# A change to a kernel

A Trainium2 kernel in raw Bass. Each change is traced through the code before it is run; then its result is given, and at the end why.

## The inputs

From the reference program:

~~~python
kernel_name = 'mk_adaln_attn_ffn_d1_seqx_r4_05c4d5'
~~~

The reference program's inputs, by name, type and shape:

~~~text
x: float32 [2, 1024, 256]
cond_1024: float32 [2, 256]
L0_cond_gate_w: float32 [768, 4]
L0_cond_gate_b: float32 [4]
L0_cond_time_w: float32 [256, 8]
L0_cond_time_b: float32 [8]
L0_cond_ew1: float32 [4, 256, 1024]
L0_cond_eb1: float32 [4, 1024]
L0_cond_ew2: float32 [4, 1024, 256]
L0_cond_eb2: float32 [4, 256]
L0_cond_sw1: float32 [256, 1024]
L0_cond_sb1: float32 [1024]
L0_cond_sw2: float32 [1024, 256]
L0_cond_sb2: float32 [256]
L0_attn_w_qkv: float32 [768, 256]
L0_attn_w_proj: float32 [256, 256]
L0_cond2_conv_b: float32 [256]
L0_cond2_Wp: float32 [256, 128]
L0_cond2_bp: float32 [128]
L0_cond2_Ws: float32 [256, 64]
L0_cond2_bs: float32 [64]
L0_cond2_A_log: float32 [64]
L0_cond2_dt_log: float32 [64]
L0_cond2_Wo: float32 [64, 256]
L0_cond2_bo: float32 [256]
L0_ffn_Wr: float32 [256, 8]
L0_ffn_br: float32 [8]
L0_ffn_W1: float32 [8, 256, 1024]
L0_ffn_W2: float32 [8, 1024, 256]
~~~

## The kernel

This version passes the check below. Parts that the changes do not touch are left out, as marked.

~~~python
from contextlib import ExitStack
import concourse.bass as bass
from concourse import mybir
F32 = mybir.dt.float32
F32R = mybir.dt.float32r
BF16 = mybir.dt.bfloat16
I32 = mybir.dt.int32
ALU = mybir.AluOpType
ACT = mybir.ActivationFunctionType
AX = mybir.AxisListType.X
P = 128
NB, L, C = 2, 1024, 256
CK = C // P
T = NB * L
LT = L // P
TT = T // P
FF = 1024
FC = FF // P
NE, TOPK = 4, 2
STEPS = NB * (1 + TOPK)
QUADS = STEPS * FC // 4
# ... lines 22 to 27 left out
RE = 8
NO_TOKEN = 2.0 * T
TILES = (T - RE) // P + RE
TW = TILES + TILES % 2
# ... lines 32 to 40 left out
def layer_kernel(nc, a, out):
    with ExitStack() as ctx:
        def sem(name):
            return ctx.enter_context(nc.semaphore(name))
# ... lines 45 to 47 left out
        cursor = [base]
        def sb(name, shape, dt, at=None):
            size = 1
            for s in shape[1:]:
                size *= s
            size *= 2 if dt == BF16 else 4
            if at is None:
                at = cursor
            off = at[0]
            at[0] = off + -(-size // 32) * 32
# ... lines 58 to 65 stand in the diff
        time_rows = sb("time_rows", [P, CK, 2 * NE], F32)
        gate_bias = sb("gate_bias", [NB, NE], F32)
        time_bias = sb("time_bias", [NB, 2 * NE], F32)
        eb2_col = sb("eb2_col", [P, CK, NE], F32)
        sb2_col = sb("sb2_col", [P, CK], F32)
        b1_col = sb("b1_col", [P, STEPS * FC], F32)
# ... lines 72 to 77 left out
        wo_sb = sb("wo_sb", [P, NB, C], F32)
        bo_col = sb("bo_col", [P, CK], F32)
        wr_sb = sb("wr_sb", [P, CK, RE], F32)
        br_row = sb("br_row", [P, RE], F32)
# ... lines 82 to 84 left out
        iota_e = sb("iota_e", [P, RE], F32)
        iota_tok = sb("iota_tok", [P, TT], F32)
        token1 = sb("token1", [P, TT], F32)
        iota_start = sb("iota_start", [P, TW + 1], F32)
        iota_lane = sb("iota_lane", [P, P], F32)
        iota_tile = sb("iota_tile", [P, TILES], F32)
# ... lines 91 to 102 left out
        route = sb("route", [P, TT, RE], F32)
        prob = sb("prob", [P, TT], F32)
        v_inv2 = sb("v_inv2", [P, TT, H], F32)
        token_s = sb("token_s", [P, TILES], I32)
        act_warm = sb("act_warm", [1, 1], F32)
        prob_s = sb("prob_s", [P, TILES], F32)
        tile_i = sb("tile_i", [P, TILES], I32)
        stage = cursor[0]
        at = [stage]
        qk_tm = [sb(f"qk_tm{b}", [P, LT, 2 * C], F32, at) for b in range(NB)]
# ... lines 113 to 119 left out
        raw2 = [sb(f"raw2_{i}", [P, 2, C], F32, at) for i in range(2)]
        w1h = [sb(f"w1h_{i}", [P, CK, P], F32R, at) for i in range(4)]
        w1l = [sb(f"w1l_{i}", [P, CK, P], F32R, at) for i in range(4)]
        w2h = [sb(f"w2h_{i}", [P, C], F32R, at) for i in range(4)]
        w2l = [sb(f"w2l_{i}", [P, C], F32R, at) for i in range(4)]
# ... lines 125 to 131 left out
        wq_h = sb("wq_h", [P, CK, 3 * C], F32R, at)
        wq_l = sb("wq_l", [P, CK, 3 * C], F32R, at)
        qkv_raw = sb("qkv_raw", [P, 3 * CK, C], F32, [stage])
        proj_raw = sb("proj_raw", [P, CK, C], F32, [stage + 8192])
        at = [x_at[0]]
# ... lines 137 to 139 left out
        at = [y_at]
        square = [sb(f"square_{i}", [P, 2, 3 * C], F32, at) for i in range(2)]
# ... lines 142 to 144 left out
        at = [after_x]
# ... lines 146 to 154 left out
        at = [wq_at]
        y_r = sb("y_r", [P, LT, HG], F32, at)
        y_d = sb("y_d", [P, LT, HG], F32, at)
        ctx_tm = sb("ctx_tm", [P, TT, C], F32, at)
# ... lines 159 to 161 left out
        top = base + ARENA - RE * WE
        w_all = sb("w_all", [P, RE, CK * FF + FC * C], F32, [top])
        spare = (base + ARENA - after_b) // WE
        at = [stage]
# ... lines 166 to 173 left out
        x3_tm = sb("x3_tm", [P, TT, C], F32, [stage + 16384])
        rt = [sb(f"rt_{i}", [P, TT, RE], F32, at) for i in range(9)]
        onehot = rt[2]
        rk = [sb(f"rk_{i}", [P, RE, TT], F32, at) for i in range(2)]
        re = [sb(f"re_{i}", [P, RE], F32, at) for i in range(4)]
        tl = sb("tl", [P, TILES, RE], F32, at)
        tf = sb("tf", [P, TILES], F32, at)
        sl = sb("sl", [P, TT], F32, at)
        past = sb("past", [P, TT, TW + 1], F32, at)
        in_tile = sb("in_tile", [P, TT, TW], F32, at)
        tile_of = sb("tile_of", [P, TT], F32, at)
        lane = sb("lane", [P, TT], F32, at)
        tile_hot = sb("tile_hot", [P, TT, 3, TW], F32R, at)
        prob_hi = sb("prob_hi", [P, TT], F32R, at)
        prob_lo = sb("prob_lo", [P, TT], F32, at)
        no_token = sb("no_token", [P, TILES], F32, at)
        token_f = sb("token_f", [P, TILES], F32, at)
        lane_hot = sb("lane_hot", [P, TT, P], F32R, [stage + 32768])
        under_route = -(-(at[0] - top) // WE)
# ... lines 193 to 201 stand in the diff
        def bank(i):
            return psum[:, i, :]
        def x2_bank(w):
            return bank((2, 3, 6, 7)[w % 4])
        parts_d = nc.dram_tensor("parts_d", [NB, 4, 3, P, L], BF16).ap()
        x3_d = nc.dram_tensor("x3_d", [T, C], F32).ap()
        x2_d = nc.dram_tensor("x2_d", [T, C], F32).ap()
# ... lines 209 to 230 left out
        act_passed = sem("act_passed")
# ... lines 232 to 290 left out
        x3_turned = sem("x3_turned")
        x3_out = sem("x3_out")
# ... lines 293 to 298 left out
        slots_done = sem("slots_done")
        lanes_made = sem("lanes_made")
        tokens_made = sem("tokens_made")
        tokens_known = sem("tokens_known")
        x3_stored = sem("x3_stored")
# ... lines 304 to 316 stand in the diff
        x2s_in = [sem(f"x2s_in{i}") for i in range(2)]
        out_stored = [sem(f"out_stored{i}") for i in range(2)]
        def wide(ap, axis, n):
            v = ap.unsqueeze(axis)
            shape = list(v.shape)
            shape[axis] = n
            return v.to_broadcast(shape)
        def after(eng, s, value):
            if not isinstance(value, int) or value > 0:
                eng.wait_ge(s, value)
        CONSTS = 6
        col = lambda ap: ap.rearrange("(k p) -> p k", p=P)
        half = [slice(N * b, N * b + N) for b in range(NB)]
# ... lines 330 to 333 left out
                       (wr_sb[:], a["Wr"].rearrange("(k p) e -> p k e", p=P)),
                       (br_row[:], a["br"].partition_broadcast(P))]
        for b in range(NB):
            late_consts += [(wo_sb[half[b], b, :], a["Wo"]), (bp_b[half[b], :], one(a["bp"][0:N])),
# ... lines 338 to 343 stand in the diff
                return units + [("qk", 0)]
            if isinstance(g, int) and g == 1:
                return (units[:8] + [("qk", 1)] + units[8:12] + [("qk", 2)] + units[12:17] + [("turn", 0)]
                        + units[17:27] + [("qk", 3)] + units[27:])
            return units[:16] + [("turn", 0)] + units[16:]
# ... lines 349 to 352 left out
        def _(sp):
            for b in range(NB):
                sp.dma_start(x_tm[:, b * LT:(b + 1) * LT, :],
# ... lines 356 to 359 left out
            def load_pair(s, i, k):
                n = 4 * s + 2 * i + k
                after(sp, w_split, 2 * n - 2)
# ... lines 363 to 365 left out
                else:
                    e = chosen[s]
                    w1 = a["ew1"][bass.ds(e, 1), :, :].rearrange("e c f -> (e c) f")
                    w2 = a["ew2"][bass.ds(e, 1), :, :].rearrange("e f c -> (e f) c")
                sp.dma_start(raw1[k][:], w1.rearrange("(k p) f -> p k f", p=P)[:, :, bass.ds(f0, 2 * P)])\
                    .then_inc(raw_in[k], 16)
                sp.dma_start(raw2[k][:], w2.rearrange("(f p) c -> p f c", p=P)[:, bass.ds(f0 // P, 2), :])\
# ... lines 373 to 378 left out
            sp.dma_start(b1_col[:, 0:FC], col(a["sb1"]),
                         allow_slow_non_contiguous=True).then_inc(b1_in, 16)
            for dst, src in ((eb2_col[:, 0, :], a["eb2"][:, 0:P].rearrange("e p -> p e")),
                             (eb2_col[:, 1, :], a["eb2"][:, P:C].rearrange("e p -> p e")),
                             (sb2_col[:], col(a["sb2"]))):
                sp.dma_start(dst, src, allow_slow_non_contiguous=True).then_inc(bias_in, 16)
            for s in range(STEPS):
                if s == 1:
# ... lines 387 to 390 left out
                    for s1 in range(1, STEPS):
                        src = a["sb1"]
                        if s1 % 3:
                            b, k = s1 // 3, s1 % 3 - 1
                            chosen[s1] = sp.value_load(expert_i[0:1, b, k:k + 1], min_val=0, max_val=NE - 1)
                            src = a["eb1"][bass.ds(chosen[s1], 1), :].rearrange("e f -> (e f)")
                        sp.dma_start(b1_col[:, s1 * FC:(s1 + 1) * FC], col(src),
# ... lines 398 to 404 left out
            def load_stacks(g):
                b, hg = g // (H // HG), g % (H // HG)
                cq = hg // 2
                r = slice(HG * D * (hg % 2), HG * D * (hg % 2) + HG * D)
# ... lines 409 to 418 left out
            def load_expert(e):
                at_e = w_all[:, RE - 1 - e, :]
                sp.dma_start(at_e[:, 0:CK * FF].rearrange("p (k f) -> p k f", k=CK),
                             a["W1"][e].rearrange("(k p) f -> p k f", p=P)).then_inc(expert_in[e], 16)
                sp.dma_start(at_e[:, CK * FF:].rearrange("p (f c) -> p f c", f=FC),
                             a["W2"][e].rearrange("(f p) c -> p f c", p=P)).then_inc(expert_in[e], 16)
            sp.wait_ge(unit_done, 2 * FC * STEPS)
# ... lines 426 to 434 left out
            for b in range(NB):
                sp.wait_ge(x2_done, (b + 1) * LT // 2)
                sp.dma_start(x2_d[b * L:(b + 1) * L, :].rearrange("(i p) c -> p i c", p=P),
                             x_tm[:, b * LT:(b + 1) * LT, :]).then_inc(x2_stored, 16)
# ... lines 439 to 442 left out
            for b in range(NB):
                sp.wait_ge(x3_out, (b + 1) * LT // 2)
# ... lines 445 to 447 left out
            for i in range(2):
                sp.wait_ge(xs_in[i], 16)
            sp.wait_ge(x2s_in[0], 16)
            for e in range(RE - under_route, RE):
                load_expert(e)
            sp.wait_ge(x2_stored, 16 * NB)
            for i in range(2):
                sp.wait_ge(out_stored[i], 16 * ((TILES + 1 - i) // 2))
        @block.gpsimd
        def _(pool):
            steps = [0]
            def link(ins):
                steps[0] += 1
                ins.then_inc(pool_step, 1)
                pool.wait_ge(pool_step, steps[0])
# ... lines 463 to 494 left out
            def split_quad(q):
                for k in range(4):
# ... lines 497 to 501 left out
                    pool.sem_inc(pool_passed, 1)
# ... lines 503 to 535 left out
            for i in range(2):
                pool.memset(xs[i][:], 0.0)
                pool.memset(x2s[i][:], 0.0).then_inc(rows_base, 1)
            pool.wait_ge(rows_base, 2)
            pool.wait_ge(tokens_known, 1)
            pool.wait_ge(x2_stored, 16 * NB)
# ... lines 542 to 556 left out
            for s in range(TILES):
# ... lines 558 to 561 left out
                pool.wait_ge(fo_out, s + 1)
                pool.indirect_dma_start(out=out_rows,
                                        out_offset=bass.IndirectOffsetOnAxis(ap=token_s[:, s:s + 1], axis=0),
                                        in_=fo[s % 2][:], in_offset=None,
                                        bounds_check=T - 1, oob_is_err=False).then_inc(out_stored[s % 2], 16)
        @block.scalar
        def _(act):
# ... lines 569 to 575 left out
            def hi_parts(m):
# ... lines 577 to 585 left out
                act.copy(dst, src).then_inc(hi_out, 1)
# ... lines 587 to 594 left out
            def gelu_quad(q, between=None, turns_from=None):
                for k in range(8):
# ... lines 597 to 601 left out
                    act.sem_inc(act_passed, 1)
                    act.activation(hid[k % 4][:], bank(k % 4), ACT.Gelu_apprx_tanh,
                                   bias=b1_col[:, bass.ds(4 * q + k // 2, 1)]).then_inc(gelu_done, 1)
# ... lines 605 to 608 left out
            def qkv_to_sbuf(b):
                for i in range(LT):
                    act.wait_ge(qkv_made, b * LT + i + 1)
                    act.copy(qk_tm[b][:, i, :], bank(2 * i % 4))
                    act.copy(v_tm[:, b * LT + i, :], bank((2 * i + 1) % 4)[:, 0:C]).then_inc(qkv_out, 1)
            def y_out(b):
                act.wait_ge(unit_done, (b + 1) * 2 * 3 * FC)
# ... lines 616 to 643 left out
            def second_part(w):
                act.wait_ge(rest1, w + 1)
                act.copy(parts[w // 2 % 2][:, 1, 512 * (w % 2):512 * (w % 2) + 512], rest[:, w % 2, :])\
# ... lines 647 to 656 left out
            with act.Fori(QB + 4, QUADS) as q:
# ... lines 658 to 660 left out
            def exps(g):
                for u in range(HG * LT):
# ... lines 663 to 665 left out
                    if j == 0:
                        after(act, av_done, LT * g + mt - 1)
                    act.activation(pexp[mt % 2][:, j, :].rearrange("p (h n) -> p h n", h=2),
                                   psum[:, 2 * r:2 * r + 2, :], ACT.Exp, scale=D ** -0.5)\
                        .then_inc(exp_done, 1)
                    if isinstance(g, int) and g == 0 and u == 19:
# ... lines 672 to 676 left out
            with act.Fori(2, GROUPS) as g:
                exps(g)
            act.wait_ge(late_in, 16 * LATE)
            def ctx_to_sbuf(w):
                act.wait_ge(ctx_turned, w + 1)
                after(act, proj_made, w - 1)
                act.copy(ctxT[w % 2][:].rearrange("p i k n -> p (i k n)"), bank(w % 2))\
                    .then_inc(ctxT_out, 1)
            def x2_to_sbuf(w):
                c, s = w % 2, slice(512 * (w // 2), 512 * (w // 2) + 512)
# ... lines 687 to 689 left out
                act.copy(x2T[:, c, s], x2_bank(w)).then_inc(x2T_out, 1)
# ... lines 691 to 701 left out
            for n in range(2):
                c = slice(512 * n, 512 * n + 512)
# ... lines 704 to 707 left out
            for n in range(2):
                c = slice(512 * n, 512 * n + 512)
                act.wait_ge(soft_exp, n + 1)
                act.activation(gate_e[:, c], gate_e[:, c], ACT.Ln, bias=1.0).then_inc(soft_log, 1)
            for n in range(2):
                c = slice(512 * n, 512 * n + 512)
# ... lines 714 to 718 left out
                act.activation(x3T[:, c, b * L + 512 * n:b * L + 512 * n + 512], bank(w % 4), ACT.Identity,
                               bias=bo_col[:, c:c + 1]).then_inc(x3T_out, 1)
            act.wait_ge(logits_out, 1)
            act.activation(route[:], route[:], ACT.Sigmoid).then_inc(route_done, 1)
            for w in range(TT // 2):
# ... lines 724 to 747 stand in the diff
                n = [0]
                def link(ins, *also):
                    n[0] += 1
                    ins.then_inc(s, 1)
                    dve.wait_ge(s, n[0])
                return link
            def stt(out, in0, scalar, in1, op0, op1):
                return dve.scalar_tensor_tensor(out=out, in0=in0, scalar=scalar, in1=in1, op0=op0, op1=op1)
            def lo_part(m):
                dve.wait_ge(hi_out, m + 1)
                src = bank(m if m < 8 else m - 7)
                if m < 8:
                    c = slice(512 * (m // 2 % 2), 512 * (m // 2 % 2) + 512)
# ... lines 761 to 766 left out
                dve.tensor_tensor(dst, src, hi.bitcast(F32), ALU.subtract).then_inc(lo_out, 1)
# ... lines 768 to 794 left out
            dve.tensor_scalar(gs[:, 5, 0:NE], gs[:, 4, 0:NE], gsc[:, 0:1], None, ALU.subtract)\
# ... lines 796 to 800 left out
            for k in range(TOPK):
# ... lines 802 to 804 left out
                link(stt(gs[:, 11, 0:NE], gs[:, 11, 0:NE], -8.0, iota_e[0:NB, 0:NE], ALU.mult, ALU.add))
# ... lines 806 to 808 left out
                if k == 0:
                    link(stt(gs[:, 10, 0:NE], gs[:, 8, 0:NE], -2.0, left, ALU.mult, ALU.add))
# ... lines 811 to 815 left out
            stt(gs[:, 5, 4:8], gs[:, 9, 0:NE], gs[:, 5, 1:2], gs[:, 10, 0:NE], ALU.mult, ALU.add)\
# ... lines 817 to 822 left out
            for q in range(2):
                for r, left_out in ((0, 2.0), (1, 1.0)):
                    stt(by_pass[:, :, 1:3, q, r], picked[:, :, 2:4], left_out, picked[:, :, 0:2],
# ... lines 826 to 897 left out
            def take_rest(w):
                dve.wait_ge(part1, w + 1)
                after(dve, part3, w - 1)
                dve.tensor_tensor(rest[:, w % 2, :], bank(0 if w % 2 else 2),
                                  parts[w // 2 % 2][:, 0, 512 * (w % 2):512 * (w % 2) + 512],
                                  ALU.subtract).then_inc(rest1, 1)
            def third_part(w):
                dve.wait_ge(part2, w + 1)
                c = slice(512 * (w % 2), 512 * (w % 2) + 512)
                dve.tensor_tensor(parts[w // 2 % 2][:, 2, c], rest[:, w % 2, :], parts[w // 2 % 2][:, 1, c],
                                  ALU.subtract).then_inc(part3, 1)
# ... lines 909 to 925 left out
            def first_part(k):
# ... lines 927 to 933 left out
                dve.tensor_tensor(rest[:], src, p1, ALU.subtract).then_inc(turned_b_read, 1)
            def other_parts(k):
# ... lines 936 to 938 left out
                dve.tensor_tensor(p3, rest[:], p2, ALU.subtract).then_inc(part3, 1)
            def take_output(g):
                dve.wait_ge(av_done, LT * (g + 1))
                after(dve, y_turned, g)
                dve.tensor_copy(yT[:].rearrange("p (h n) -> p h n", h=2), psum[:, 6:8, :]).then_inc(yT_out, 1)
            def finish_group(b, hg):
# ... lines 945 to 963 left out
                dve.tensor_tensor(ctx_tm[:, bass.ds(b * LT, LT), bass.ds(hg * HG * D, HG * D)].rearrange(
                    "p i (j d) -> p i j d", d=D), y_tm[:], y_dot[:], ALU.subtract).then_inc(ctx_done, 1)
# ... lines 966 to 1005 left out
            for n in range(2):
                c = slice(512 * n, 512 * n + 512)
                dve.wait_ge(seq_made, n + 1)
                link(dve.tensor_scalar(seq_u[:, c], bank(2 + n), bs_col[:, 0:1], None, ALU.add))
            for n in range(2):
                c = slice(512 * n, 512 * n + 512)
                dve.wait_ge(seq_made, n + 3)
                link(dve.tensor_scalar(gate_b[:, c], bank(n), bp_b[:, 0:1], None, ALU.add))
                stt(gate_e[:, c], gate_b[:, c], -1.0, gate_b[:, c], ALU.mult, ALU.min).then_inc(neg_abs, 1)
            dve.wait_ge(decay_e, 2)
            link(stt(decay[:, 4:6], decay[:, 0:2], 0.0, decay[:, 2:4], ALU.max, ALU.add))
            link(dve.tensor_tensor(decay[:, 6:7], decay[:, 4:5], decay[:, 5:6], ALU.mult))
            link(dve.tensor_scalar(decay[:, 6:7], decay[:, 6:7], -1.0, 1.0, ALU.mult, ALU.add))
            for n in range(2):
                c = slice(512 * n, 512 * n + 512)
                dve.wait_ge(soft_log, n + 1)
                link(stt(gate_b[:, c], gate_b[:, c], 0.0, gate_e[:, c], ALU.max, ALU.add))
                link(stt(gate_b[:, c], gate_b[:, c], decay[:, 5:6], seq_u[:, c], ALU.mult, ALU.mult))
# ... lines 1024 to 1029 left out
            dve.tensor_tensor(route[:], bank(7)[:, 0:TT * RE].rearrange("p (i e) -> p i e", e=RE),
# ... lines 1031 to 1033 left out
            link(dve.tensor_tensor(rt[0][:], route[:], wide(prob[:], 2, RE), ALU.is_equal))
            link(stt(rt[1][:], rt[0][:], -float(RE), wide(iota_e[:], 1, TT), ALU.mult, ALU.add))
            link(dve.tensor_reduce(sl[:], rt[1][:], AX, ALU.min))
            stt(onehot[:], wide(iota_e[:], 1, TT), -float(RE), wide(sl[:], 2, RE), ALU.add, ALU.is_equal)\
                .then_inc(onehot_done, 1)
            link(dve.tensor_copy(prob_hi[:], prob[:]))
            link(dve.tensor_tensor(prob_lo[:], prob[:], prob_hi[:].bitcast(F32), ALU.subtract))
            dve.wait_ge(ranks_made, 1)
            within = bank(0)[:, 0:TT * RE].rearrange("p (i e) -> p i e", e=RE)
            link(dve.tensor_copy(rt[3][:].rearrange("p i e -> p (i e)"), bank(1)[:, 0:TT * RE]))
            total, k, step = rt[3], 3, 1
            while step < TT:
                src, dst = rt[k], rt[k + 1]
                dve.tensor_copy(dst[:, 0:step, :], src[:, 0:step, :])
                link(dve.tensor_tensor(dst[:, step:, :], src[:, step:, :], src[:, 0:TT - step, :], ALU.add))
                k, step = k + 1, 2 * step
            running = rt[k]
            link(dve.tensor_tensor(rt[0][:], running[:], total[:], ALU.subtract))
            link(dve.tensor_tensor(rt[1][:], within, rt[0][:], ALU.add))
            link(dve.tensor_tensor(rk[0][:], wide(running[:, TT - 1, :], 2, TT), wide(iota_tok[:], 1, RE),
# ... lines 1054 to 1056 left out
            link(dve.tensor_tensor_scan(re[2][:], ones[:, 0:RE], re[1][:], 0.0, ALU.mult, ALU.add))
            link(dve.tensor_tensor(re[3][:], re[2][:], re[1][:], ALU.subtract))
            link(stt(rt[8][:], wide(re[3][:], 1, TT), float(P), rt[1][:], ALU.mult, ALU.add))
            link(dve.tensor_tensor(rt[0][:], rt[8][:], onehot[:], ALU.mult))
            link(dve.tensor_reduce(sl[:], rt[0][:], AX, ALU.add))
            link(dve.tensor_tensor(past[:], wide(sl[:], 2, TW + 1), wide(iota_start[:], 1, TT), ALU.is_ge))
            dve.tensor_reduce(tile_of[:], past[:, :, 1:TW], AX, ALU.add)
            link(dve.tensor_tensor(in_tile[:], past[:, :, 0:TW], past[:, :, 1:], ALU.subtract))
            link(stt(lane[:], tile_of[:], -float(P), sl[:], ALU.mult, ALU.add))
            dve.tensor_tensor(tile_hot[:, :, 0, :], in_tile[:], wide(token1[:], 2, TW), ALU.mult)
            dve.tensor_tensor(tile_hot[:, :, 1, :], in_tile[:], wide(prob_hi[:].bitcast(F32), 2, TW), ALU.mult)
            dve.tensor_tensor(tile_hot[:, :, 2, :], in_tile[:], wide(prob_lo[:], 2, TW), ALU.mult)
            for n in range(2):
                i8 = slice(8 * n, 8 * n + 8)
                dve.tensor_tensor(lane_hot[:, i8, :], wide(lane[:, i8], 2, P), wide(iota_lane[:], 1, 8),
                                  ALU.is_equal).then_inc(lanes_made, 1)
            link(dve.tensor_tensor(tl[:], wide(iota_tile[:], 2, RE), wide(re[2][:], 1, TILES), ALU.is_ge))
            link(dve.tensor_reduce(tf[:], tl[:], AX, ALU.add))
            link(dve.tensor_scalar(tf[:], tf[:], float(RE - 1), None, ALU.min))
            dve.tensor_scalar(tile_i[:], tf[:], -1.0, float(RE - 1), ALU.mult, ALU.add).then_inc(slots_done, 1)
            dve.wait_ge(tokens_made, 1)
            link(dve.tensor_scalar(no_token[:], bank(2)[:, 0:TILES], 0.0, NO_TOKEN, ALU.is_equal, ALU.mult))
            link(stt(token_f[:], bank(2)[:, 0:TILES], -1.0, no_token[:], ALU.add, ALU.add))
# ... lines 1080 to 1115 stand in the diff
                for c in range(CK):
                    o = bank(0)[:, (b * CK + c) * 3:(b * CK + c) * 3 + 3]
                    for i in range(LT):
                        ins = pe.matmul(o, x_tm[:, b * LT + i, c * P:(c + 1) * P], region_mask[:, i, :],
                                        start=(i == 0), stop=(i == LT - 1))
                ins.then_inc(region_sums, 1)
            pe.wait_ge(consts_made, 1)
            for m in range(12):
# ... lines 1124 to 1132 left out
                for n in range(4):
                    if m < 8:
                        c, i = m % 2, 4 * (m // 2) + n
                        src = x_tm[:, i, c * P:(c + 1) * P]
# ... lines 1137 to 1141 left out
                    ins = pe.transpose(bank(m if m < 8 else m - 7)[:, n * P:(n + 1) * P], src, ident[:])
# ... lines 1143 to 1152 left out
            def three(o, w, x, first, last):
                for n, (i, j) in enumerate(((0, 0), (0, 1), (1, 0))):
                    ins = pe.matmul(o, w[i], x[j], start=first and n == 0, stop=last and n == 2)
                return ins
            def up(b, v, k):
                j, t = k // 2, k % 2
                u = v // 2 if isinstance(v, int) else None
                if t == 0:
                    pe.wait_ge(w_split, 4 * (v - k) // 8 + j + 1 if u is not None else (v - k) // 2 + j + 1)
                after(pe, gelu_done, v - 3)
                s = slice(512 * t, 512 * t + 512)
                for c in range(CK):
                    ins = three(bank(k % 4), (w1h[j][:, c, :], w1l[j][:, c, :]),
# ... lines 1166 to 1168 left out
            def down(b, v, k, first, last):
                j, t = k // 2, k % 2
                pe.wait_ge(h_split, v + 1)
                for c in range(CK):
                    s = slice(c * P, (c + 1) * P)
                    ins = three(bank(4 + 2 * t + c), (w2h[j][:, s], w2l[j][:, s]), (hh[k % 4][:], hl[k % 4][:]),
                                first, last)
                ins.then_inc(unit_done, 1)
            def quad(b, q, first=False, last=False, turns_from=None):
                for k in range(8):
# ... lines 1179 to 1183 left out
                    if k < 6:
                        up(b, 8 * q + k + 2, k + 2)
                    elif not last:
                        up(b, 8 * (q + 1) + k - 6, k - 6)
# ... lines 1188 to 1240 left out
            def turn(g, r):
# ... lines 1242 to 1277 left out
            def values(g, i, mt, h):
# ... lines 1279 to 1283 left out
                for j in range(HG):
                    ins = pe.matmul(psum[VW * j:VW * j + VW, 6 + h, :], v_ones[i][:, mt, j, :],
# ... lines 1286 to 1289 left out
            def group(g, i, first=False):
                if isinstance(g, int) and g < 2:
# ... lines 1292 to 1295 left out
                for pos, (what, u) in enumerate(order):
                    pair_free(g, order, pos)
                    if what == "turn":
                        turn(g - 1, pos % 3)
# ... lines 1300 to 1312 left out
            with pe.Fori(2, GROUPS, 2) as g:
# ... lines 1314 to 1317 left out
            def turn_ctx(w):
                pe.wait_ge(ctx_done, 4 if w < 4 else 8)
                after(pe, ctxT_out, w - 1)
                for n in range(4):
                    ins = pe.transpose(bank(w % 2)[:, n * P:(n + 1) * P],
                                       ctx_tm[:, 2 * w + n // 2, (n % 2) * P:(n % 2 + 1) * P], ident[:])
# ... lines 1324 to 1326 left out
            def project(w):
                pe.wait_ge(ctxT_out, w + 1)
                after(pe, x2_done, w - 1)
                for n in range(4):
                    i, c = n // 2, n % 2
                    ins = pe.matmul(bank(4 + w % 2)[:, i * C:(i + 1) * C], ctxT[w % 2][:, i, c, :], projT[:, c, :],
                                    start=(c == 0), stop=(c == CK - 1))
                ins.then_inc(proj_made, 1)
            def turn_x2(w):
# ... lines 1336 to 1338 left out
                after(pe, x2T_out, w - 3)
                for n in range(4):
                    ins = pe.transpose(x2_bank(w)[:, n * P:(n + 1) * P],
                                       x_tm[:, 4 * (w // 2) + n, (w % 2) * P:(w % 2 + 1) * P], ident[:])
                ins.then_inc(x2_turned, 1)
            for w in range(4):
# ... lines 1345 to 1347 left out
                if w == 0:
                    turn(GROUPS - 1, 1)
# ... lines 1350 to 1356 left out
                if w == 5:
                    turn_x2(4)
                    turn_x2(5)
            turn_x2(6)
# ... lines 1361 to 1367 stand in the diff
            for k, (w, src) in ((1, (ws_sb[:], x2T)), (0, (wp_sb[:, :, 0:N], convT)), (2, (wp_sb[:, :, N:2 * N], convT))):
                if k == 0:
                    pe.wait_ge(conv_done, NB)
                for n in range(2):
                    for c in range(CK):
                        for b in range(NB):
                            s = slice(b * L + 512 * n, b * L + 512 * n + 512)
                            ins = pe.matmul(psum[half[b], 2 * k + n, :], w[:, c, :], src[:, c, s],
                                            start=(c == 0), stop=(c == CK - 1))
                    ins.then_inc(seq_made, 1)
            keep_warm(4)
            for w in range(8):
# ... lines 1380 to 1382 left out
                after(pe, x3T_out, w - 3)
                pe.matmul(bank(w % 4), wo_sb[:, b, c * P:(c + 1) * P], seq_u[:, 512 * n:512 * n + 512],
                          start=True, stop=True).then_inc(x3T_made, 1)
            for n in range(2):
                for b in range(NB):
                    pe.wait_ge(x3T_out, 4 * n + 2 * b + 2)
                    for i in range(b * LT + 4 * n, b * LT + 4 * n + 4):
                        for c in range(CK):
                            ins = pe.matmul(bank(7)[:, i * RE:(i + 1) * RE], x3T[:, c, i * P:(i + 1) * P],
                                            wr_sb[:, c, :], start=(c == 0), stop=(c == CK - 1))
            ins.then_inc(logits_made, 1)
            def rank():
                pe.wait_ge(onehot_done, 1)
                flat = onehot[:].rearrange("p i e -> p (i e)")
                pe.matmul(bank(0)[:, 0:TT * RE], tri[:], flat, start=True, stop=True)
                pe.matmul(bank(1)[:, 0:TT * RE], ones[:], flat, start=True, stop=True).then_inc(ranks_made, 1)
            for w in range(TT // 2):
                if w == 4:
                    rank()
                after(pe, x3_out, w - 3)
                for n in range(4):
                    i, c = 2 * w + n // 2, n % 2
                    ins = pe.transpose(bank(3 + w % 4)[:, n * P:(n + 1) * P],
                                       x3T[:, c, i * P:(i + 1) * P], ident[:])
# ... lines 1407 to 1456 stand in the diff
                if i % 8 == 0:
                    pe.wait_ge(lanes_made, i // 8 + 1)
# ... lines 1459 to 1472 stand in the diff
            tile(TILES - 1, 0, 0, up=False, turn=False)
_INS = {"x": "x", "cond": "cond_1024", "gate_w": "L0_cond_gate_w", "gate_b": "L0_cond_gate_b",
        "time_w": "L0_cond_time_w", "time_b": "L0_cond_time_b", "ew1": "L0_cond_ew1", "eb1": "L0_cond_eb1",
        "ew2": "L0_cond_ew2", "eb2": "L0_cond_eb2", "sw1": "L0_cond_sw1", "sb1": "L0_cond_sb1",
# ... lines 1477 to 1480 left out
def kernel(**inputs):
# ... lines 1482 to 1491 left out
    out = nc.dram_tensor("out_0", (NB, L, C), F32, kind="ExternalOutput").ap()
# ... lines 1493 to 1495 left out
~~~

## The check

Each version is built for the chip and then run in the instruction-level simulator with its race detector on. The run must end, and the outputs must be finite and agree with the reference within bounds. A version can fail by a data race, a semaphore race, a deadlock, NaN or inf, wrong values, a read of memory that it has not written, or a refusal by the build. The simulator fills memory that was never written with NaN and refuses most reads of bytes that still belong to an earlier tile.

## Change 1, to the kernel above

~~~diff
--- before.py
+++ after.py
@@ -58,8 +58,11 @@
             assert at[0] <= base + ARENA, (name, at[0] - base - ARENA)
             return nc.alloc_sbuf_tensor_at(name, shape, dt, offset=off)
         ident = sb("ident", [P, P], F32)
+        split_at = cursor[0]
         x_tm = sb("x_tm", [P, TT, C], F32)
         v_tm = sb("v_tm", [P, TT, C], F32)
+        w_hi = sb("w_hi", [P, 4, CK * 512], F32R, [split_at])
+        w_lo = sb("w_lo", [P, 4, CK * 512], F32R, [split_at + 16384])
         projT = sb("projT", [P, CK, C], F32)
         cond_col = sb("cond_col", [P, CK, NB], F32)
         gate_rows = sb("gate_rows", [P, 3 * CK, NE], F32)
@@ -193,9 +196,11 @@
         at = [stage]
         xs = [sb(f"xs_{i}", [P, C], F32, at) for i in range(2)]
         x2s = [sb(f"x2s_{i}", [P, C], F32, at) for i in range(2)]
-        xsT = [sb(f"xsT_{i}", [P, CK, P], F32, at) for i in range(2)]
+        xsT_hi = [sb(f"xsT_hi{i}", [P, CK, P], F32R, at) for i in range(2)]
+        xsT_lo = [sb(f"xsT_lo{i}", [P, CK, P], F32R, at) for i in range(2)]
         fh = [sb(f"fh_{i}", [P, FF], F32, at) for i in range(2)]
-        fhT = [sb(f"fhT_{i}", [P, FC, P], F32, at) for i in range(2)]
+        fhT_hi = sb("fhT_hi", [P, FC, P], F32R, at)
+        fhT_lo = sb("fhT_lo", [P, FC, P], F32R, at)
         fo = [sb(f"fo_{i}", [P, C], F32, at) for i in range(2)]
         assert at[0] <= top
         psum = ctx.enter_context(nc.psum_tensor("psum", [P, 8, 512], F32))
@@ -304,13 +309,18 @@
         expert_in = [sem(f"expert_in{e}") for e in range(RE)]
         xs_in = [sem(f"xs_in{i}") for i in range(2)]
         xs_turned = sem("xs_turned")
-        xsT_out = sem("xsT_out")
-        fh_made = sem("fh_made")
+        x_hi_out = sem("x_hi_out")
+        x_lo_out = sem("x_lo_out")
+        w1_hi = sem("w1_hi")
+        w1_split = sem("w1_split")
+        w1_used = sem("w1_used")
+        w2_hi = sem("w2_hi")
+        w2_split = sem("w2_split")
+        w2_used = sem("w2_used")
         fh_out = sem("fh_out")
         fh_turned = sem("fh_turned")
-        fhT_act = sem("fhT_act")
-        fhT_dve = sem("fhT_dve")
-        fo_made = sem("fo_made")
+        fhT_hi_out = sem("fhT_hi_out")
+        fhT_lo_out = sem("fhT_lo_out")
         fo_out = sem("fo_out")
         x2_stored = sem("x2_stored")
         rows_base = sem("rows_base")
@@ -338,6 +348,24 @@
                             (bp_c[half[b], :], one(a["bp"][N:2 * N])), (bs_col[half[b], :], one(a["bs"])),
                             (decay[half[b], 0:1], one(a["A_log"])), (decay[half[b], 1:2], one(a["dt_log"]))]
         LATE = len(late_consts)
+        def quarter(e, q):
+            if q < 2:
+                w = w_all[:, bass.ds(e, 1), 0:CK * FF].rearrange("p e (k h n) -> p (e k) h n", k=CK, h=2)
+                return w[:, :, q, :]
+            a0 = CK * FF + (q - 2) * 1024
+            return w_all[:, bass.ds(e, 1), a0:a0 + 1024].rearrange("p e (k n) -> p (e k) n", k=CK)
+        def split_quarter(w, q):
+            return w[:, q, :].rearrange("p (k n) -> p k n", k=CK)
+        def steps(eng, step):
+            for s in range(-2, RE - 2):
+                step(s, s % 2, s // 2)
+            with eng.Fori((RE - 2) // 2, (TILES - 3) // 2) as m:
+                step(2 * m, 0, m)
+                step(2 * m + 1, 1, m)
+            for s in range(TILES - 3, TILES - 1):
+                step(s, s % 2, s // 2)
+        def is_tile(s):
+            return not isinstance(s, int) or 0 <= s < TILES
         def turns(g):
             units = [("scores", u) for u in range(HG * LT)]
             if isinstance(g, int) and g == 0:
@@ -724,24 +752,40 @@
                 act.wait_ge(x3_turned, w + 1)
                 act.copy(x3_tm[:, 2 * w:2 * w + 2, 0:C], bank(3 + w % 4).rearrange("p (i c) -> p i c", i=2))\
                     .then_inc(x3_out, 1)
-            def gelu_tile(s, i):
-                act.wait_ge(fh_made, s + 1)
-                after(act, fh_turned, s - 1)
-                act.activation(fh[i][:].rearrange("p (h n) -> p h n", h=2), psum[:, 2 * i:2 * i + 2, :],
-                               ACT.Gelu).then_inc(fh_out, 1)
-            def turn_tile(s, i):
-                act.wait_ge(fh_turned, s + 1)
-                after(act, fo_made, s - 1)
-                act.copy(fhT[i][:, 0:4, :].rearrange("p f n -> p (f n)"), bank(4)).then_inc(fhT_act, 1)
+            def act_step(s, i, m):
+                e1 = act.value_load(tile_i[0:1, bass.ds(s + 1, 1)], min_val=0, max_val=RE - 1) if is_tile(s + 1) else None
+                e2 = act.value_load(tile_i[0:1, bass.ds(s + 2, 1)], min_val=0, max_val=RE - 1) if is_tile(s + 2) else None
+                if is_tile(s + 1):
+                    act.wait_ge(w1_used, 2 * s + 4)
+                    after(act, fh_turned, s)
+                    act.activation(fh[1 - i][:].rearrange("p (h n) -> p h n", h=2),
+                                   psum[:, 2 * (1 - i):2 * (1 - i) + 2, :], ACT.Gelu).then_inc(fh_out, 1)
+                if is_tile(s + 2):
+                    act.wait_ge(xs_turned, s + 3)
+                    after(act, w1_used, 2 * s + 2)
+                    act.copy(xsT_hi[i][:].rearrange("p k n -> p (k n)"), bank(6)[:, 0:C]).then_inc(x_hi_out, 1)
+                    if isinstance(s, int) and s + 2 < RE:
+                        act.wait_ge(expert_in[s + 2], 32)
+                    for h in range(2):
+                        after(act, w1_used, 2 * s + 3 + h)
+                        act.sem_inc(act_passed, 1)
+                        act.copy(split_quarter(w_hi, h), quarter(e2, h)).then_inc(w1_hi, 1)
+                if is_tile(s + 1):
+                    for q in range(2):
+                        after(act, w2_used, 2 * s + 1 + q)
+                        act.sem_inc(act_passed, 1)
+                        act.copy(split_quarter(w_hi, 2 + q), quarter(e1, 2 + q)).then_inc(w2_hi, 1)
+                        if q == 0:
+                            act.wait_ge(fh_turned, s + 2)
+                            after(act, w2_used, 2 * s + 2)
+                            for h in range(2):
+                                act.copy(fhT_hi[:, 4 * h:4 * h + 4, :].rearrange("p f n -> p (f n)"), bank(4 + h))\
+                                    .then_inc(fhT_hi_out, 1)
             act.activation(act_warm[:], ones[0:1, 0:1], ACT.Gelu)
             act.wait_ge(x3_stored, 16 * NB)
-            gelu_tile(0, 0)
-            turn_tile(0, 0)
-            with act.Fori(1, TILES, 2) as s:
-                gelu_tile(s, 1)
-                turn_tile(s, 1)
-                gelu_tile(s + 1, 0)
-                turn_tile(s + 1, 0)
+            act.wait_ge(x2_stored, 16 * NB)
+            act.wait_ge(slots_done, 1)
+            steps(act, act_step)
         @block.vector
         def _(dve):
             def chain(s):
@@ -1080,36 +1124,42 @@
             dve.tensor_copy(token_s[:], token_f[:]).then_inc(tokens_known, 1)
             link(dve.tensor_copy(prob_s[:], bank(2)[:, 2 * TW:2 * TW + TILES]))
             link(dve.tensor_tensor(prob_s[:], bank(2)[:, TW:TW + TILES], prob_s[:], ALU.add))
-            def x_tile(s, i):
-                dve.wait_ge(xs_turned, s + 1)
-                after(dve, fh_made, s - 1)
-                dve.tensor_copy(xsT[i][:].rearrange("p k n -> p (k n)"), bank(6)[:, 0:C]).then_inc(xsT_out, 1)
-            def h_tile(s, i):
-                dve.wait_ge(fh_turned, s + 1)
-                after(dve, fo_made, s - 1)
-                dve.tensor_copy(fhT[i][:, 4:8, :].rearrange("p f n -> p (f n)"), bank(5)).then_inc(fhT_dve, 1)
-            def o_tile(s, i, n):
-                dve.wait_ge(fo_made, s + 1)
-                dve.wait_ge(x2s_in[i], 16 * n + 16)
-                after(dve, out_stored[i], 16 * n)
-                p = prob_s[:, bass.ds(s, 1)]
-                stt(fo[i][:], bank(7)[:, 0:C], p, x2s[i][:], ALU.mult, ALU.add)\
+            def dve_step(s, i, m):
+                e1 = dve.value_load(tile_i[0:1, bass.ds(s + 1, 1)], min_val=0, max_val=RE - 1) if is_tile(s + 1) else None
+                e2 = dve.value_load(tile_i[0:1, bass.ds(s + 2, 1)], min_val=0, max_val=RE - 1) if is_tile(s + 2) else None
+                if is_tile(s + 2):
+                    dve.wait_ge(x_hi_out, s + 3)
+                    dve.tensor_tensor(xsT_lo[i][:].rearrange("p k n -> p (k n)"), bank(6)[:, 0:C],
+                                      xsT_hi[i][:].rearrange("p k n -> p (k n)").bitcast(F32), ALU.subtract)\
+                        .then_inc(x_lo_out, 1)
+                    for h in range(2):
+                        dve.wait_ge(w1_hi, 2 * s + 5 + h)
+                        dve.tensor_tensor(split_quarter(w_lo, h), quarter(e2, h),
+                                          split_quarter(w_hi, h).bitcast(F32), ALU.subtract).then_inc(w1_split, 1)
+                if not isinstance(s, int) or s >= 0:
+                    o_tile(s, i, m)
+                if is_tile(s + 1):
+                    for q in range(2):
+                        dve.wait_ge(w2_hi, 2 * s + 3 + q)
+                        dve.tensor_tensor(split_quarter(w_lo, 2 + q), quarter(e1, 2 + q),
+                                          split_quarter(w_hi, 2 + q).bitcast(F32), ALU.subtract)\
+                            .then_inc(w2_split, 1)
+                        if q == 0:
+                            for h in range(2):
+                                dve.wait_ge(fhT_hi_out, 2 * s + 3 + h)
+                                f = slice(4 * h, 4 * h + 4)
+                                dve.tensor_tensor(fhT_lo[:, f, :].rearrange("p f n -> p (f n)"), bank(4 + h),
+                                                  fhT_hi[:, f, :].rearrange("p f n -> p (f n)").bitcast(F32),
+                                                  ALU.subtract).then_inc(fhT_lo_out, 1)
+            def o_tile(s, i, m):
+                dve.wait_ge(w2_used, 2 * s + 2)
+                dve.wait_ge(x2s_in[i], 16 * m + 16)
+                after(dve, out_stored[i], 16 * m)
+                stt(fo[i][:], bank(7)[:, 0:C], prob_s[:, bass.ds(s, 1)], x2s[i][:], ALU.mult, ALU.add)\
                     .then_inc(fo_out, 1)
-            def tile(s, i, n, turn=True):
-                h_tile(s, i)
-                if turn:
-                    x_tile(s + 2, i)
-                o_tile(s, i, n)
             dve.wait_ge(x3_stored, 16 * NB)
-            x_tile(0, 0)
-            x_tile(1, 1)
-            for s in range(3):
-                tile(s, s % 2, s // 2)
-            with dve.Fori(1, (TILES - 3) // 2) as m:
-                tile(2 * m + 1, 1, m)
-                tile(2 * m + 2, 0, m + 1)
-            tile(TILES - 2, 1, (TILES - 3) // 2, turn=False)
-            tile(TILES - 1, 0, (TILES - 1) // 2, turn=False)
+            steps(dve, dve_step)
+            o_tile(TILES - 1, 0, TILES // 2)
         @block.tensor
         def _(pe):
             def region_sum(b):
@@ -1361,7 +1411,7 @@
             turn_x2(7)
             def keep_warm(n):
                 for k in range(n):
-                    pe.matmul(bank(6), ident[:], x_tm[:, 0:2, :].rearrange("p i c -> p (i c)"),
+                    pe.matmul(bank(6), ident[:], projT[:].rearrange("p k c -> p (k c)"),
                               start=(k == 0), stop=(k == n - 1))
             pe.wait_ge(late_in, 16 * LATE)
             pe.wait_ge(x2T_out, TT // 2)
@@ -1407,66 +1457,51 @@
                 ins.then_inc(x3_turned, 1)
             def turn_x(s, i, n):
                 pe.wait_ge(xs_in[i], 16 * n)
-                after(pe, xsT_out, s)
+                after(pe, x_lo_out, s)
                 for c in range(CK):
                     ins = pe.transpose(bank(6)[:, c * P:(c + 1) * P], xs[i][:, c * P:(c + 1) * P], ident[:])
                 ins.then_inc(xs_turned, 1)
-            def expert_of(s):
-                return pe.value_load(tile_i[0:1, bass.ds(s, 1)], min_val=0, max_val=RE - 1)
-            def expert_up(s, i, e):
-                if isinstance(s, int) and s < RE:
-                    pe.wait_ge(expert_in[s], 32)
-                pe.wait_ge(xsT_out, s + 1)
+            def expert_up(s, i):
+                pe.wait_ge(x_lo_out, s + 1)
                 after(pe, fh_out, s - 1)
                 for h in range(2):
+                    pe.wait_ge(w1_split, 2 * s + h + 1)
                     for c in range(CK):
-                        w = w_all[:, bass.ds(e, 1), c * FF + 512 * h:c * FF + 512 * h + 512]
-                        ins = pe.matmul(psum[:, 2 * i + h, :], xsT[i][:, c, :], w.rearrange("p e n -> p (e n)"),
-                                        start=(c == 0), stop=(c == CK - 1))
-                ins.then_inc(fh_made, 1)
+                        w = slice(512 * c, 512 * c + 512)
+                        ins = three(psum[:, 2 * i + h, :], (xsT_hi[i][:, c, :], xsT_lo[i][:, c, :]),
+                                    (w_hi[:, h, w], w_lo[:, h, w]), c == 0, c == CK - 1)
+                    ins.then_inc(w1_used, 1)
             def turn_h(s, i):
                 pe.wait_ge(fh_out, s + 1)
-                after(pe, fhT_act, s)
-                after(pe, fhT_dve, s)
+                after(pe, fhT_lo_out, 2 * s)
                 for f in range(FC):
                     ins = pe.transpose(psum[:, 4 + f // 4, (f % 4) * P:(f % 4 + 1) * P],
                                        fh[i][:, f * P:(f + 1) * P], ident[:])
                 ins.then_inc(fh_turned, 1)
             def expert_down(s, i):
-                e = expert_of(s)
-                pe.wait_ge(fhT_act, s + 1)
-                pe.wait_ge(fhT_dve, s + 1)
                 after(pe, fo_out, s)
-                for f in range(FC):
-                    w = w_all[:, bass.ds(e, 1), CK * FF + f * C:CK * FF + (f + 1) * C]
-                    ins = pe.matmul(bank(7)[:, 0:C], fhT[i][:, f, :], w.rearrange("p e n -> p (e n)"),
-                                    start=(f == 0), stop=(f == FC - 1))
-                ins.then_inc(fo_made, 1)
+                for q in range(2):
+                    pe.wait_ge(fhT_lo_out, 2 * s + q + 1)
+                    pe.wait_ge(w2_split, 2 * s + q + 1)
+                    for f in range(4 * q, 4 * q + 4):
+                        w = slice((f % 4) * C, (f % 4 + 1) * C)
+                        ins = three(bank(7)[:, 0:C], (fhT_hi[:, f, :], fhT_lo[:, f, :]),
+                                    (w_hi[:, 2 + q, w], w_lo[:, 2 + q, w]), f == 0, f == FC - 1)
+                    ins.then_inc(w2_used, 1)
             def tile(s, i, n, up=True, turn=True):
-                if up:
-                    e_next = expert_of(s + 1)
                 turn_h(s, i)
                 if up:
-                    expert_up(s + 1, 1 - i, e_next)
+                    expert_up(s + 1, 1 - i)
                 if turn:
                     turn_x(s + 2, i, n)
                 expert_down(s, i)
-            pe.wait_ge(x3_out, TT // 2)
-            keep_warm(7)
-            for i in range(TT):
-                if i % 8 == 0:
-                    pe.wait_ge(lanes_made, i // 8 + 1)
-                ins = pe.matmul(bank(2)[:, 0:3 * TW], lane_hot[:, i, :],
-                                tile_hot[:, i].rearrange("p a s -> p (a s)"), start=(i == 0), stop=(i == TT - 1))
-            ins.then_inc(tokens_made, 1)
             pe.wait_ge(slots_done, 1)
             keep_warm(4)
             turn_x(0, 0, 1)
-            expert_up(0, 0, expert_of(0))
+            expert_up(0, 0)
             turn_x(1, 1, 1)
-            for s in range(RE - 1):
-                tile(s, s % 2, s // 2 + 2)
-            with pe.Fori((RE - 1) // 2, (TILES - 3) // 2) as m:
+            tile(0, 0, 2)
+            with pe.Fori(0, (TILES - 3) // 2) as m:
                 tile(2 * m + 1, 1, m + 2)
                 tile(2 * m + 2, 0, m + 3)
             tile(TILES - 2, 1, 0, turn=False)
~~~

### Trace

1. The hunks in order.
   - SBUF: `w_hi` is placed at `split_at` and `w_lo` at `split_at + 16384`, over `x_tm` and `v_tm`.
   - Stage: `xsT` and `fhT` become hi/lo pairs in F32R.
   - Semaphores: `xsT_out`, `fh_made`, `fhT_act`, `fhT_dve` and `fo_made` go. `x_hi_out`, `x_lo_out`, `w1_*`, `w2_*`, `fhT_hi_out` and `fhT_lo_out` come.
   - Helpers: `quarter`, `split_quarter`, `steps` and `is_tile` are added.
   - Scalar: `act_step` does Gelu and the hi copies, touching banks 0-6.
   - Vector: `dve_step` subtracts the lo parts, and `o_tile` reads bank 7.
   - Tensor: `keep_warm` reads `projT`. The expert matmuls become `three`.
   - Tensor, last hunk: the block from `pe.wait_ge(x3_out, TT // 2)` to `ins.then_inc(tokens_made, 1)` is removed. The RE-peeled tiles become one peeled tile.

2. Overlay bytes. `x_tm` is 16*256*4 = 16384 bytes per partition, and so is `v_tm`. `w_hi` is 4*1024*4 = 16384 bytes and `w_lo` the same, so each covers exactly one old tensor. Does a late reader of `x_tm` collide with the first `w_hi` write? Scalar now waits `x2_stored` for `16 * NB`, which covers the store's read of `x_tm`. PE's reads in `turn_x2` precede `x2_turned`, which precedes Scalar's own x2T copies. `keep_warm` was the other late reader, and it was moved to `projT`, whose shape [128, 512] matches. For `v_tm`, the last attention work precedes the last `ctx_done` and the end of the x2 chain. This closes.

3. Stage growth. `xsT` goes from 2*1024 to 4*1024 bytes, adding 2048. `fhT` goes from two 4096-byte tiles to two 4096-byte tiles, adding nothing. The total against `top` cannot be formed, because `base` and `ARENA` are not printed.

4. Step counts. TILES = 2040//128 + 8 = 23. `steps` runs s = -2..5, then m = 3..9 (s = 6..19), then s = 20 and 21. `x_hi_out` rises for tiles 0..22, and Gelu runs for tiles 0..22. On PE, `tile(0)`, then m = 0..9 gives tiles 1..20, then 21 and 22. The counts agree.

5. First trip, s = -2. Scalar waits `xs_turned` ≥ 1, copies `xsT_hi[0]`, waits `expert_in[0]`, then writes `w_hi` quarters 0 and 1. Vector waits `x_hi_out` ≥ 1 and `w1_hi` ≥ 1, 2. PE's `expert_up(0,0)` waits `x_lo_out` ≥ 1 and `w1_split` ≥ 1, 2, so `w1_used` becomes 2. At s = -1 Scalar's Gelu waits `w1_used` ≥ 2*(-1)+4 = 2. This matches.

6. Middle trip, s = 6. Gelu of tile 7 waits `w1_used` ≥ 16, which is 2*8 for tiles 0..7. `w_hi` quarter 0 for tile 8 waits ≥ 15, the first half of tile 7. Quarter 1 waits ≥ 16. `w2` quarter 0 for tile 7 waits `w2_used` ≥ 13, the first half of tile 6, and PE reaches it in `expert_down(6)`. That one needs tile 6's parts, issued at s = 5. There is no cycle. Last trip, s = 21: only tile 22's Gelu and w2 run, and `o_tile(22, 0, 11)` waits `w2_used` ≥ 46 = 2*23. This closes.

7. Operands. Each `three` multiplies F32R by F32R, with producers writing F32R tiles. Vector's subtract has one PSUM input (bank 6, or 4+h) and one SBUF input. The Trainium skill's PSUM page allows one tensor input from PSUM, so this is legal. The weight subtracts take two SBUF inputs that both start at partition 0.

8. The removed PE block. What went with it? The old lines were the matmul into `bank(2)[:, 0:3 * TW]` from `lane_hot` and `tile_hot` over 16 values of i, ended by `ins.then_inc(tokens_made, 1)`. The new PE text goes from the body of `tile` straight to `pe.wait_ge(slots_done, 1)`. No added line contains `tokens_made`, `lane_hot` or `lanes_made`. The two lines with `i % 8` and `i // 8` in the listing belong to that old loop: the hunk spans 1407 to 1472, and counting its old lines puts them at 1457 and 1458, both marked `-`.

9. Who still waits? Vector's unchanged lines after `slots_done` are `dve.wait_ge(tokens_made, 1)` and then the reads of `bank(2)[:, 0:TILES]`. Could an unseen line increment it? The old block's increment by 1 was the one fitting that wait of 1, and it stood after the matmuls that fill bank 2. No other printed line touches the semaphore. With it removed, the count stays 0 and Vector stops there.

10. Following the stop. `tokens_known` is incremented by Vector after that wait, so it never rises. GpSimd stops at `pool.wait_ge(tokens_known, 1)`, so the row gathers behind it do not run. PE passes `slots_done`, runs `keep_warm(4)`, then stops in `turn_x(0, 0, 1)` at `xs_in[0]` ≥ 16. Scalar stops at `xs_turned` ≥ 1. SP stops at its `tokens_known` wait. Every queue is stuck, on any schedule.

11. The other removed wait, `x3_out` ≥ 8. The transpose for w = 7 writes bank 3+3 = 6, and Scalar copies it out for `x3_out` = 8. PE's last printed guard is `x3_out` ≥ 4. After `slots_done`, `keep_warm(4)` writes bank 6. Does `slots_done` imply the w = 7 copy? Vector's printed chain waits `ranks_made` and logits but never `x3_out`, so no printed edge orders them. This is a possible race on bank 6, met before PE stops. In time the Scalar copies need only eight short instructions, while Vector must run some twenty linked operations after `ranks_made`, so actual overlap is improbable. A detector that judges by edges alone could still report it.

12. Weighing. The new hi/lo split is consistent in counts and operands. The certain fault is the missing producer of `tokens_made`: Vector waits for ever and all other engines follow. The bank 6 exposure comes from the same deletion and depends on how order is judged. The forecast is a hang, with a data race as the lesser alternative.

Verdict before the run: it deadlocks (chance of passing: 2 in 100).

### Result

The version failed with a data race.

~~~text
PsumBankConflict: PSUM bank conflict (core 0): PE WRITE(psum) and the earlier Activation READ(psum) both use PSUM bank 6, partitions 0-31, and nothing orders them: the earlier instruction is Activation instruction #495 and engine PE is only synchronized with Activation instructions through #491.
Prior Instruction I-2011 : ACT TensorCopy wait:S[x3_turned]>=8 out=[dt.float32@x3_tm_175_set+3584:[[4096, 128], [1, 512]]] in=[dt.float32@psum_set+3072:[[4096, 128], [1, 512]]]  update:S[x3_out]++1
Current Instruction I-7239 :  PE Matmult wait:S[slots_done]>=1 out=[dt.float32@psum_set+3072:[[4096, 128], [1, 512]]] in=[dt.float32@projT_54_set:[[512, 128], [1, 512]], dt.float32@ident_49_set:[[128, 128], [1, 128]]] start_tensor_calc=True stop_tensor_calc=False tile_size=(128, 128) tile_position=(0, 0) 
~~~

## Trying a fix

Step 11 holds: Activation #495 is the `w = 7` copy from bank 6; PE knows only #491, the `w = 3` copy behind `x3_out` >= 4. Steps 8 to 10 give the hang behind it. Restore the `x3_out` wait and the token matmuls ahead of `slots_done`.

~~~diff
--- before.py
+++ after.py
@@ -1496,4 +1496,11 @@
                     turn_x(s + 2, i, n)
                 expert_down(s, i)
+            pe.wait_ge(x3_out, TT // 2)
+            for i in range(TT):
+                if i % 8 == 0:
+                    pe.wait_ge(lanes_made, i // 8 + 1)
+                ins = pe.matmul(bank(2)[:, 0:3 * TW], lane_hot[:, i, :],
+                                tile_hot[:, i].rearrange("p a s -> p (a s)"), start=(i == 0), stop=(i == TT - 1))
+            ins.then_inc(tokens_made, 1)
             pe.wait_ge(slots_done, 1)
             keep_warm(4)
~~~

`x3_out` >= 8 covers the last bank 6 copy before `keep_warm(4)`, and `tokens_made` reaches 1 after bank 2 is filled, releasing Vector and then GpSimd. `expert_up(1, 1)` rewrites bank 2 only after `x_lo_out` >= 2, behind Vector's reads. The split tiles now run for the first time: their counts close, but overlays on `x_tm`, `v_tm` and the stage, and waits in left-out GpSimd lines, remain a risk. Chance of passing: 80 in 100.

The patched version passed the check.

The run confirms that the restored wait orders the bank 6 copies and that, with the token matmuls back, the run ends with agreeing outputs; the patched version was not run on a chip. The patch cures both faults and adds no order that the kernel lacked before the change. It leaves out `keep_warm(7)`, so those seven matmuls stay removed. The forecast's left-out GpSimd waits were a stated guess at risk, not part of the repair.

## Why change 1 failed

The deciding rule is the checker's, from its message: accesses by two engines to one PSUM bank on the same partitions need an ordering edge. The Trainium skill's PSUM page adds that a TensorE write and a ScalarE read on one bank and quadrant at once raise `PSUM_COLLISION`.

Before the change, `pe.wait_ge(x3_out, TT // 2)` protected the bank. `slots_done` does not replace it, because Vector's printed chain before it has no wait on `x3_out`.

On a chip. The failing version has no such edge there either, though Vector's long chain makes real overlap unlikely. It would likely hang anyway, because Vector waits for a `tokens_made` that nothing raises (not run).

The trace in hindsight. Step 12 went wrong. Step 11 had found the pair and had written that the race is "met before PE stops". Step 12 then ranked the hang first because it is certain, and step 11 discounted the race as "improbable".

That weighed the race by overlap in time, although step 11 had itself noted that a detector judging by edges alone could report it. The checker judges by edges, so missing order is enough however late `keep_warm(4)` runs. The order in PE's program settles the rest: `pe.wait_ge(slots_done, 1)`, then `keep_warm(4)`, then `turn_x(0, 0, 1)`, where PE would block. Vector raises `slots_done` before its wait on `tokens_made`, so PE reaches the conflicting write before the deadlock can be complete.

The hang in steps 9 and 10 follows from the printed code, but no run showed it alone; the patched version has neither fault. Step 2 closed the `v_tm` overlay without quoting a line. The counts in steps 4 to 6 recount correctly, but step 6's "only" for s = 21 is wrong: Vector also runs `o_tile(21, 1, 10)` in that step.

To carry over. When a block is deleted from an engine's queue, list the waits that go with it and check the engine's later uses of the memory they guarded, PSUM banks included. The checker reports an unordered access by two engines to one bank and the same partitions, reached before the engine blocks, ahead of a deadlock, however unlikely the overlap in time.
